# A change to a kernel

A Trainium2 kernel in raw Bass. Each change is traced through the code before it is run; then its result is given, and at the end why.

## The kernel

This version passes the check below. Parts that the changes do not touch are left out, as marked.

~~~python
from contextlib import ExitStack
import concourse.bass as bass
from concourse import mybir
ALU = mybir.AluOpType
ACT = mybir.ActivationFunctionType
F32 = mybir.dt.float32
I32 = mybir.dt.int32
I16 = mybir.dt.int16
AX_X = mybir.AxisListType.X
N, E, D = 6250, 100000, 160
S, V = 64, 32
P = 128
NT = -(-N // P)
# ... lines 14 to 16 left out
REST = P * EM
NLAST = E - REST - P
# ... lines 19 to 25 stand in the diff
OFF_BUCKET = 64 * P
HC = 4
RING = 4
ROUNDS = EC // (RING * HC)
# ... lines 30 to 33 left out
SLOT_OPS = 11
ROW_D = dict(w=40, a16=0, a10=16, a8=26, sh=34, dl=38, idx=39)
ROW_S = dict(w=71, a64=0, sh=64, dl=69, idx=70)
LAYERS = [
    dict(aw=385, xw=450, col=ROW_D["a16"], by_act=1, wn=192, rows=ROW_D, nout=161),
    dict(aw=384, xw=450, col=ROW_D["a10"], by_act=1, wn=192, rows=ROW_D, nout=320),
    dict(aw=480, xw=544, col=ROW_S["a64"], by_act=3, wn=224, rows=ROW_S, nout=192),
    dict(aw=384, xw=450, col=ROW_D["a8"], by_act=2, wn=192, rows=ROW_D, nout=161),
]
VM0, COUNT, CROSS = 96, 384, 384
PAIR_STEP = ROW_D["w"]
PAIR_ROWS = PAIR_STEP + ROW_D["sh"]
NC_IDENT, NC_TRI, NC_IOTA, NC_ONES, NC_BUCKET, NC_STEP = 0, 128, 256, 384, 512, 512 + NT
# ... lines 47 to 58 left out
def gnn_kernel(nc, A, out):
    with ExitStack() as ctx:
        sem = lambda name: ctx.enter_context(nc.semaphore(name))
        rows_d = nc.dram_tensor("rows_by_dst", (SLOTS, ROW_D["w"]), F32).ap()
        rows_s = nc.dram_tensor("rows_by_src", (SLOTS, ROW_S["w"]), F32).ap()
        table = nc.dram_tensor("node_table", (NT * P, D), F32).ap()
# ... lines 65 to 68 left out
        top = [0]
        def cut(*shape):
            n = 1
            for s in shape:
                n *= s
            off = top[0]
            top[0] += n
            assert top[0] <= TOTAL, (top[0], TOTAL)
            v = arena[:, off:off + n]
            if len(shape) == 2:
                v = v.rearrange("p (a b) -> p a b", b=shape[1])
            elif len(shape) == 3:
                v = v.rearrange("p (a b c) -> p a b c", b=shape[1], c=shape[2])
            elif len(shape) == 4:
                v = v.rearrange("p (a b c d) -> p a b c d", b=shape[1], c=shape[2], d=shape[3])
            return v
        const = cut(NCONST)
        ident = const[:, NC_IDENT:NC_IDENT + P]
        tri = const[:, NC_TRI:NC_TRI + P]
        iota = const[:, NC_IOTA:NC_IOTA + P]
# ... lines 89 to 117 left out
        top[0] = work_base
        vec_sq, vec_norm = cut(EC, 3), cut(3, EC)
        top[0] = work_base
# ... lines 121 to 124 left out
        top[0] = TOTAL - keep
# ... lines 126 to 129 left out
        for L, c in enumerate(LAYERS):
# ... lines 131 to 133 left out
            b["agg"] = cut(NT, c["aw"])
            b["w1"] = {0: lambda: cut(128), 1: lambda: cut(2, 100), 2: lambda: cut(64), 3: lambda: cut(128)}[L]()
            b["w2"] = cut(c["wn"] if L == 1 else 2 * c["wn"])
            if L == 3:
                b["wmid"] = cut(128)
# ... lines 139 to 141 left out
            b["om"] = cut(3, c["nout"])
            if L == 2:
# ... lines 144 to 163 stand in the diff
            b["hTv"] = [cut(P) for _ in range(2)]
            b["u"] = [cut(352) for _ in range(2)]
            b["utmp"] = [cut(320) for _ in range(2)]
            b["sk"] = [cut(192) for _ in range(2)]
            b["scal"] = [cut(8) for _ in range(2)]
            top[0] = rings
            b["_pad"] = cut(2 * D + 4 * P + 2 * 352 + 2 * 320 + 2 * 192 + 16)
            b["aggS"] = [cut(c["aw"]) for _ in range(2)]
            if L == 2:
                b["aTA"] = [cut(P) for _ in range(2)]
            b["aTB"] = [cut(4, P) for _ in range(2)]
# ... lines 175 to 180 stand in the diff
                assert top[0] <= KEPT
                top[0] = rings + 2 * D + 4 * P + 2 * 352 + 2 * 320 + 2 * 192 + 16
                st16, st10, st8, st4 = ([cut(CC, w) for _ in range(2)] for w in (16, 10, 8, 4))
                pay_d = [cut(CC, ROW_D["w"]) for _ in range(2)]
                adr = [cut(CC).bitcast(I32) for _ in range(2)]
                pay_rest = cut(2, ROW_D["w"])
                assert top[0] <= rings + 8000
            B.append(b)
        B[2]["ws"] = arena[:, B[2]["agg_off"] + 20000:B[2]["agg_off"] + 21280].rearrange("p (a b) -> p a b", b=640)
        bank = ctx.enter_context(nc.psum_tensor("bank", [P, 8, 512], F32))
# ... lines 191 to 196 stand in the diff
        x_in = sem("x_in")
        weights_in = sem("weights_in")
# ... lines 199 to 216 left out
        rows_in = [sem(f"rows_in{i}") for i in range(4)]
        gath_in = [sem(f"gath_in{i}") for i in range(4)]
        prod_free = sem("prod_free")
        turned, turned_sb, hidden1, hidden1_sb, hidden2, hidden_sb = (
            sem(n) for n in ("turned", "turned_sb", "hidden1", "hidden1_sb", "hidden2", "hidden_sb"))
        e_scaled, dot_step = sem("e_scaled"), sem("dot_step")
        w_ready, first_products, copies_done, x_ready = sem("w_ready"), sem("first_products"), sem("copies_done"), sem("x_ready")
# ... lines 224 to 247 left out
        def weight_loads(L):
# ... lines 249 to 287 left out
            if L == 0:
                for g in range(2):
                    at = PAIR_STEP * g + c["col"]
                    r.append((b["w1"][at:at + 16, 64 * g:64 * g + 64], A["L0_gnn_Wfc1"]))
                    r.append((hi[64 * g:64 * g + 64, 192:384], A["L0_gnn_Wfc2"]))
            if L == 1:
                for g in range(2):
                    at = PAIR_STEP * g + c["col"]
# ... lines 296 to 301 left out
            if L == 3:
                for g in range(2):
                    at = PAIR_STEP * g + c["col"]
# ... lines 305 to 310 left out
        def first_round(L, part):
            at = 0
            for l in range(L + 1):
                for name, n in (("pre", IN_PRE[l - 1] if l else 0), ("edges", IN_EDGES[l] if l < 2 else 0),
# ... lines 315 to 317 left out
                    at += n
        def stage_of(L, k):
            return 4 * L + k - 1
        tile_at = lambda t: bass.ds(X0 + t * D, D)
        x_tile = lambda t: arena[:, tile_at(t)]
        def agg_tile(L, t):
            return arena[:, bass.ds(B[L]["agg_off"] + t * LAYERS[L]["aw"], LAYERS[L]["aw"])]
        def out_count(upto, s):
            tiles = NT - NT // 2 if s == 0 else NT // 2
            return sum(16 * tiles * (2 if L == 2 else 1) for L in range(upto))
# ... lines 328 to 334 stand in the diff
        mask_off = sq_off + NT
        ln_rstd_off = mask_off + 2 * NT + 3 * NT
        ln_bias_off = ln_rstd_off + NT
        def arena_col(off, t):
            return arena[:, off + t:off + t + 1] if isinstance(t, int) else arena[:, bass.ds(t + off, 1)]
        @block.sync
        def _(sp):
# ... lines 342 to 352 left out
            for name, at, w in (("edge_attr_16", ROW_D["a16"], 16), ("edge_attr_10", ROW_D["a10"], 10),
                                ("edge_attr_8", ROW_D["a8"], 8), ("edge_attr_4", ROW_D["sh"], 4)):
                sp.dma_start(pay_rest[:, 0, at:at + w], A[name][REST:REST + P, :]).then_inc(rest_in, 16)
                sp.dma_start(pay_rest[0:NLAST, 1, at:at + w], A[name][REST + P:E, :]).then_inc(rest_in, 16)
# ... lines 357 to 386 left out
            def load_payload(r, s):
# ... lines 388 to 390 left out
                col = r * (RING * HC) + HC * s
# ... lines 392 to 402 left out
            for L, c in enumerate(LAYERS):
# ... lines 404 to 415 left out
                def store(t, s, k):
                    sp.wait_ge(u_ready, k + 2)
                    sp.dma_start(table[bass.ds(t * P, P), :], b["u"][s][:, 0:D]).then_inc(table_out[s], 16)
                    if L == 2:
                        sp.dma_start(skip_dram[bass.ds(t * P, P), :], b["u"][s][:, 160:352]).then_inc(table_out[s], 16)
# ... lines 421 to 443 left out
                if L == 0:
                    sp.wait_ge(prefilled_s, 16 * -(-(SLOTS * ROW_S["w"] // P) // 2048))
                stage(sp, stage_of(L, 2))
                R = rows_s if L == 2 else rows_d
                w = c["rows"]["w"]
                per_quad = R.rearrange("(q p u) w -> p q (u w)", p=P, u=4)
                def load(q, s, k):
                    sp.wait_ge(x_ready, k)
                    sp.wait_ge(copies_done, k)
                    sp.dma_start(b["rows"][s].rearrange("p a b -> p (a b)"), per_quad[:, q, :] if isinstance(q, int) else
# ... lines 454 to 460 stand in the diff
                if moving:
                    load_iteration(0, first_round(L, "edges"))
                    with sp.Fori(1, moving) as i:
# ... lines 464 to 471 stand in the diff
                if L == 2:
                    def fetch(t, s, k):
                        if k is not None:
                            sp.wait_ge(o_y, k)
                        sp.dma_start(b["sk"][s], skip_dram[bass.ds(t * P, P), :]).then_inc(skip_in[s], 16)
# ... lines 477 to 488 left out
        def _(pool):
# ... lines 490 to 492 left out
            def scatter_rows(i, s):
                pool.wait_ge(payload_ready, i * 2 + (s + 1))
                pool.sem_inc(pool_steps, 1)
                for j in range(CC):
                    pool.indirect_dma_start(
                        out=rows_d, out_offset=bass.IndirectOffsetOnAxis(ap=adr[s][:, j:j + 1], axis=0),
                        in_=pay_d[s][:, j, :], in_offset=None).then_inc(scattered[s], 16)
            def scatter_rest():
                pool.wait_ge(rest_in, 16 * 8)
                pool.sem_inc(pool_steps, 1)
                pool.wait_ge(rest_ready, 1)
                pool.sem_inc(pool_steps, 1)
# ... lines 505 to 508 left out
            def send(s, j, r):
                last = isinstance(r, int) and r == ROUNDS - 1 and s == RING - 1
                if last and j > 1:
                    return
                n = (P, NLAST)[j] if last else P
                if j == 0:
                    pool.wait_ge(payload_in[s], r * 32 + (48 if last else 32))
                    pool.sem_inc(pool_steps, 1)
                w = ROW_S["w"]
                pool.indirect_dma_start(
                    out=rows_s, out_offset=bass.IndirectOffsetOnAxis(ap=pay_s[s].bitcast(I32)[0:n, j, w:w + 1], axis=0),
                    in_=pay_s[s][0:n, j, 0:w], in_offset=None).then_inc(sent[s], 16)
# ... lines 521 to 530 left out
            for L, c in enumerate(LAYERS):
                b = B[L]
                first = [b["w1"], b["w2"]] + ([b["wmid"]] if L == 3 else []) + [b["ws"], b["pv"], b["oa"], b["om"]] + ([b["oc"]] if L == 2 else [])
# ... lines 534 to 537 left out
                if L == 0:
                    pool.wait_ge(prefilled_d, 16 * -(-(SLOTS * ROW_D["w"] // P) // 2048))
                    pool.sem_inc(pool_steps, 1)
# ... lines 541 to 547 left out
                else:
# ... lines 549 to 553 left out
                        send_rounds(first_round(L, "pre"), IN_PRE[L - 1])
                    if L == 2:
# ... lines 556 to 586 stand in the diff
                if L == 2:
                    def take(t, s, k):
# ... lines 589 to 596 left out
        def _(act):
            act.wait_ge(const_in, 16)
            def load_chunk(k, s):
                for name, st in (("edge_attr_16", st16), ("edge_attr_10", st10), ("edge_attr_8", st8), ("edge_attr_4", st4)):
                    w = A[name].shape[1]
                    act.dma_start(st[s].rearrange("p c w -> p (c w)"),
                                  A[name][0:REST, :].rearrange("(p c) w -> p (c w)", c=EM)[:, bass.ds(k * (CC * w), CC * w)]).then_inc(stage_in[s], 16)
            def fill(i, s, more=True):
                k = i * 2 + s
                cols = bass.ds(k * CC, CC)
# ... lines 607 to 618 left out
                act.activation(pay_[:, :, r["sh"]:r["sh"] + 4], st4[s], ACT.Copy).then_inc(payload_ready, 1)
# ... lines 620 to 631 left out
            for L, c in enumerate(LAYERS):
# ... lines 633 to 650 left out
                def normed(t, s, k):
                    act.wait_ge(hT_ready, k)
                    act.activation(b["h"][s], x_tile(t), ACT.Relu, bias=arena_col(ln_bias_off, t),
                                   scale=arena_col(ln_rstd_off, t)).then_inc(h_ready, 1)
                def second(t, s, k):
                    act.wait_ge(f_ready, k)
                    act.activation(b["utmp"][s], bank[:, f_bank(L, s) + 1, 0:320], ACT.Copy, scale=arena_col(nv_off + NT, t)).then_inc(f_tmp, 1)
                NB = NT * L
                if L == 0:
# ... lines 660 to 662 left out
                    act.activation(pay_rest[:, :, r["dl"]:r["dl"] + 1], low_d[:, EM:EM + 2].rearrange("p (c o) -> p c o", o=1), ACT.Copy).then_inc(rest_ready, 1)
# ... lines 664 to 683 left out
                    for t in range(NT - 3, NT):
                        second(t, t % 2, NB + t + 1)
# ... lines 686 to 752 stand in the diff
                    act.activation(b["aggS"][s], agg_tile(L, t), ACT.Copy, scale=arena_col(recip_off, t) if L == 0 else 1.0).then_inc(agg_st, 1)
                def after(t, s, k):
                    if L == 1:
                        act.wait_ge(o_ready, k)
                        act.activation(b["utmp"][s][:, 0:160], bank[:, 4 + s, 160:320], ACT.Copy, scale=arena_col(mask_off + NT, t)).then_inc(o_tmp, 1)
# ... lines 758 to 780 left out
        def _(pe):
            pe.sem_inc(hT_ready, 2)
            pe.sem_inc(agg_T, 2)
# ... lines 784 to 789 left out
            for L, c in enumerate(LAYERS):
# ... lines 791 to 803 left out
                def turn_h(s, k):
                    pe.wait_ge(h_ready, k)
                    pe.transpose(bank[0:96, s, P:2 * P], b["h"][s][:, 64:160], ident)
                    pe.transpose(bank[0:64, s, 0:P], b["h"][s][:, 0:64], ident).then_inc(hT_ready, 1)
# ... lines 808 to 828 left out
                        turn_h(1 - s, i * 2 + (NB + s + 2))
                        mix(s, i * 2 + (NB + s + 1), i * 2 + (NB + s + 1))
# ... lines 831 to 908 stand in the diff
                    a = b["aggS"][s]
                    if L == 2:
                        pe.transpose(bank[0:96, 2 * s, 0:P], a[:, CROSS:CROSS + 96], ident)
                    for v in range(4):
                        ins = pe.transpose(bank[0:96, 2 * s + 1, P * v:P * (v + 1)], a[:, 96 * v:96 * v + 96], ident)
# ... lines 914 to 941 left out
        def _(dve):
            step = Count(dve_step)
# ... lines 944 to 951 stand in the diff
            dve.sem_inc(node_x, 2)
            dve.memset(idx_d[:, EM:ES], OFF_BUCKET).then_inc(off_set, 1)
# ... lines 954 to 962 left out
            for o, (idx, addr, low, landed) in enumerate(((idx_d, addr_d, low_d, idx_in), (idx_s, addr_s, low_s, idx_s_in))):
# ... lines 964 to 971 left out
                def count(k, buf):
                    dve.tensor_scalar(buf[:, 0:EC], bucket[:, 0:EC], bval(k), 0.0, ALU.is_equal, ALU.add,
                                      accum_out=totals[:, bass.ds(k, 1)]).then_inc(dve_step, 1)
# ... lines 975 to 1000 left out
                def chunk_slots(k, s):
                    cols, at = bass.ds(k * CC, CC), lambda n: k * SLOT_OPS + n + 1
# ... lines 1003 to 1051 left out
            half = (NT + 1) // 2
# ... lines 1053 to 1060 left out
            for L, c in enumerate(LAYERS):
                b = B[L]
                xw, wn = c["xw"], c["wn"]
# ... lines 1064 to 1139 left out
                def finish(t, s, k, kout, ks):
# ... lines 1141 to 1144 left out
                    if L == 1:
                        dve.wait_ge(f_tmp, ks)
                        dve.scalar_tensor_tensor(out=u[:, 0:320], in0=f[:, 0:320], scalar=arena_col(nv_off, t), in1=b["utmp"][s],
                                                 op0=ALU.mult, op1=ALU.add).then_inc(u_ready, 1)
                    elif L == 2:
                        dve.tensor_copy(u[:, 0:352], f[:, 0:352]).then_inc(u_ready, 1)
                    else:
                        dve.tensor_scalar(u[:, 0:320], f[:, 0:320], arena_col(nv_off, t), None, ALU.mult).then_inc(u_ready, 1)
                    if L != 2:
                        dve.wait_ge(u_ready, k + 2)
                        dve.tensor_tensor(x_tile(t), x_tile(t), u[:, 160:320], ALU.add)
# ... lines 1156 to 1160 left out
                with dve.Fori(0, NT // 2 - 1) as i:
                    for s in range(2):
                        evacuate(1 - s, i * 2 + (NB + s + 4))
# ... lines 1164 to 1191 stand in the diff
                    if L == 2:
# ... lines 1193 to 1230 stand in the diff
                if L == 0:
                    counts = b["agg"][:, :, COUNT]
# ... lines 1233 to 1240 left out
                def result(t, s, k, ks, kk, k_skip):
# ... lines 1242 to 1244 left out
                    if L in (0, 3):
                        sc = b["scal"][s][:, 0:1]
                        dve.tensor_scalar(sc, o[:, 0:1], arena_col(sq_off, t), None, ALU.mult).then_inc(dve_step, 1)
                        dve.wait_ge(dve_step, ks)
                        dve.scalar_tensor_tensor(out=xt, in0=o[:, 1:161], scalar=sc, in1=xt, op0=ALU.mult, op1=ALU.add).then_inc(node_x, 1)
                    if L == 1:
                        dve.wait_ge(o_tmp, kk)
                        dve.scalar_tensor_tensor(out=u[:, 0:160], in0=o[:, 0:160], scalar=arena_col(mask_off, t), in1=b["utmp"][s][:, 0:160],
                                                 op0=ALU.mult, op1=ALU.add).then_inc(dve_step, 1)
                        dve.wait_ge(dve_step, ks)
                        dve.tensor_tensor(xt, xt, u[:, 0:160], ALU.add).then_inc(node_x, 1)
                    if L == 2:
                        dve.wait_ge(skip_in[s], k_skip)
                        dve.tensor_tensor(u[:, 0:192], o[:, 0:192], b["sk"][s], ALU.add).then_inc(o_y, 1)
# ... lines 1259 to 1261 left out
                        dve.tensor_tensor(u[:, 256:352].rearrange("p (v m) -> p v m", m=3), u[:, 96:192].rearrange("p (v m) -> p v m", m=3),
                                          gt[:, 64:96].unsqueeze(2).to_broadcast([P, 32, 3]), ALU.mult).then_inc(dve_step, 1)
                        dve.wait_ge(dve_step, ks)
                        dve.tensor_tensor(xt, xt, u[:, 192:352], ALU.add).then_inc(node_x, 1)
# ... lines 1266 to 1290 left out
~~~

## The check

Each version is built for the chip and then run in the instruction-level simulator with its race detector on. The run must end, and the outputs must be finite and agree with the reference within bounds. A version can fail by a data race, a semaphore race, a deadlock, NaN or inf, wrong values, a read of memory that it has not written, or a refusal by the build. The simulator fills memory that was never written with NaN and refuses most reads of bytes that still belong to an earlier tile.

## Change 1, to the kernel above

~~~diff
--- before.py
+++ after.py
@@ -19,7 +19,7 @@
 PAIRS = -(-((E + NT * 255) // 256) // 8) * 8
 QUADS = PAIRS // 2
 ITERS = PAIRS // 8
-SLOTS = (QUADS + 2) * 512
+SLOTS = (QUADS + 3) * 512
 CC = 30
 CHUNKS = EM // CC
 ES = (CHUNKS + 1) * CC
@@ -144,20 +144,21 @@
                 b["oc"] = cut(c["nout"])
             rings = top[0]
             b["rows"] = [cut(4, c["rows"]["w"]) for _ in range(4)]
-            b["gath"] = [cut(2, D) for _ in range(4)]
-            b["X"] = [cut(2, c["xw"]) for _ in range(2)]
-            b["S"] = [cut(2, P) for _ in range(2)]
-            b["esh"] = [cut(2, 3, V) for _ in range(2)]
-            b["dot"] = [cut(2, V) for _ in range(2)]
+            b["gath"] = [cut(4, D) for _ in range(4)]
+            b["X"] = [cut(4, c["xw"]) for _ in range(2)]
+            b["S"] = [cut(4, P) for _ in range(2)]
+            b["esh"] = [cut(4, 3, V) for _ in range(2)]
+            b["dot"] = [cut(4, V) for _ in range(2)]
             if L == 2:
-                b["cA"], b["cB"] = ([cut(2, 3, V) for _ in range(4)] for _ in range(2))
-                b["cC"] = [cut(2, 3, V) for _ in range(2)]
+                b["cA"], b["cB"] = ([cut(4, 3, V) for _ in range(2)] for _ in range(2))
+                b["cC"] = [cut(4, 3, V) for _ in range(2)]
             else:
-                b["E0"] = [cut(2, D) for _ in range(4)]
+                b["E0"] = [cut(4, D) for _ in range(2)]
             b["tT"] = [cut(4 if L == 2 else 2, P) for _ in range(2)]
             b["hT"] = [cut(4 if L == 1 else 2, P) for _ in range(2)]
             if L == 3:
                 b["h1T"] = [cut(2, P) for _ in range(2)]
+            rings_end = top[0]
             top[0] = rings
             b["h"] = [cut(D) for _ in range(2)]
             b["hTs"] = [cut(P) for _ in range(2)]
@@ -175,6 +176,7 @@
             if L in (0, 1, 3):
                 top[0] = max(top[0], rings + 8000)
             b["ws"] = cut(2, 640) if L != 2 else None
+            top[0] = max(top[0], rings_end)
             assert L > 1 or top[0] <= KEPT
             if L == 0:
                 addr_d, low_d, idx_s = cut(ES).bitcast(I32), cut(ES), cut(ES).bitcast(I32)
@@ -191,6 +193,14 @@
         onehot_p = bank[:, 2:5, :].rearrange("p a b -> p (a b)")[:, 0:NT * (CC + 1)].rearrange("p (k c) -> p k c", c=CC + 1)
         bucket_p = bank[:, 5, 0:NT]
         f_bank = lambda L, s: 6 + s if L == 0 else 4 + 2 * s
+        def w_bank(s):
+            return bank[:, 2 + 2 * s:4 + 2 * s, :].rearrange("p g (v w) -> p v g w", v=2)
+        def turn_bank(u, n=1):
+            return bank[:, 0, P * u:P * (u + n)]
+        def hidden_bank(u, n=1):
+            return bank[:, 1, P * u:P * (u + n)]
+        def hidden2_bank(u, n=1):
+            return bank[:, 0, 256 + P * u:256 + P * (u + n)]
         stage_end, front_end = sem("stage_end"), sem("front_end")
         const_in = sem("const_in")
         idx_in, idx_s_in, off_set, zero_set = sem("idx_in"), sem("idx_s_in"), sem("off_set"), sem("zero_set")
@@ -328,7 +338,7 @@
         def rows_base(L, q):
             return L * (ITERS + (1 if q < 2 else 0))
         def gath_base(L, s):
-            return L * (2 * ITERS + (1 if s == 0 else 0))
+            return L * (ITERS + (1 if s == 0 else 0))
         nv_off = X0 + NT * D
         recip_off = nv_off + 3 * NT
         sq_off = recip_off + NT
@@ -454,7 +464,7 @@
                                  per_quad[:, bass.ds(q, 1), :].rearrange("p a b -> p (a b)")).then_inc(rows_in[s], 16)
                 def load_iteration(i, r):
                     for s in range(4):
-                        load(i * 4 + s, s, i * 8 + ((PAIRS + 1) * L + 2 * s + 2))
+                        load(i * 4 + s, s, i * 4 + ((QUADS + 1) * L + s + 1))
                         if r is not None:
                             load_payload(r, s)
                 moving = IN_EDGES[L] if L < 2 else 0
@@ -464,8 +474,8 @@
                         load_iteration(i, i + first_round(L, "edges"))
                 with sp.Fori(moving, ITERS) as i:
                     load_iteration(i, None)
-                for s in range(2):
-                    load(QUADS + s, s, (PAIRS + 1) * L + 2 * (QUADS + s) + 2)
+                for s in range(3 if L == 3 else 2):
+                    load(QUADS + s, s, (QUADS + 1) * L + QUADS + s + 1)
                 stage(sp, stage_of(L, 3))
                 if L < 2:
                     load_rounds(first_round(L, "post"), IN_POST[L])
@@ -556,31 +566,29 @@
                         for s in range(RING):
                             pool.wait_ge(sent[s], 16 * HC * ROUNDS - (16 * (HC - 2) if s == RING - 1 else 0))
                 stage(pool, stage_of(L, 2))
-                def gather(rs, q, s, k_rows, k_free):
-                    pool.wait_ge(rows_in[q], k_rows)
+                def gather(s, k_rows, k_free, r):
+                    pool.wait_ge(rows_in[s], k_rows)
                     pool.sem_inc(pool_steps, 1)
                     pool.wait_ge(prod_free, k_free)
                     pool.sem_inc(pool_steps, 1)
-                    for g in range(2):
-                        u = 2 * (rs % 2) + g
+                    for u in range(4):
                         col = c["rows"]["idx"]
                         pool.indirect_dma_start(
-                            out=b["gath"][s][:, g, :], out_offset=None, in_=table,
-                            in_offset=bass.IndirectOffsetOnAxis(ap=b["rows"][q].bitcast(I32)[:, u, col:col + 1], axis=0),
+                            out=b["gath"][s][:, u, :], out_offset=None, in_=table,
+                            in_offset=bass.IndirectOffsetOnAxis(ap=b["rows"][s].bitcast(I32)[:, u, col:col + 1], axis=0),
                         ).then_inc(gath_in[s], 16)
+                        if r is not None:
+                            send(s, u, r)
                 def gather_iteration(i, r):
-                    for k in range(8):
-                        gather(k, k // 2, k % 4, i * 16 + 16 * (rows_base(L, k // 2) + 1), i * 8 + ((PAIRS + 1) * L + k + 1))
-                        if r is not None:
-                            for j in range(HC // 2):
-                                send(k // 2, HC // 2 * (k % 2) + j, r)
+                    for s in range(4):
+                        gather(s, i * 16 + 16 * (rows_base(L, s) + 1), i * 4 + ((QUADS + 1) * L + s + 1), r)
                 moving = IN_EDGES[L] if L < 2 else 0
                 if moving:
                     with pool.Fori(0, moving) as i:
                         gather_iteration(i, i + first_round(L, "edges"))
                 with pool.Fori(moving, ITERS) as i:
                     gather_iteration(i, None)
-                gather(0, 0, 0, 16 * (rows_base(L, 0) + ITERS + 1), (PAIRS + 1) * L + PAIRS + 1)
+                gather(0, 16 * (rows_base(L, 0) + ITERS + 1), (QUADS + 1) * L + QUADS + 1, None)
                 stage(pool, stage_of(L, 3))
                 if L < 2:
                     send_rounds(first_round(L, "post"), IN_POST[L])
@@ -686,67 +694,73 @@
                 stage(act, stage_of(L, 2))
                 def act_turn(par, kt):
                     act.wait_ge(turned, kt)
-                    rowsn, cols = (ROW_S["w"], 512) if L == 2 else (PAIR_ROWS, 256)
-                    act.activation(b["tT"][par][0:rowsn, :, :], bank[0:rowsn, 0, 0:cols].rearrange("p (a b) -> p a b", b=P),
-                                   ACT.Copy).then_inc(turned_sb, 1)
+                    tT = b["tT"][par]
+                    if L == 2:
+                        act.activation(tT[0:ROW_S["w"], :, :], turn_bank(0, 4)[0:ROW_S["w"], :].rearrange("p (a b) -> p a b", b=P), ACT.Copy).then_inc(turned_sb, 1)
+                    else:
+                        act.activation(tT[0:PAIR_ROWS, :, :], turn_bank(0, 2)[0:PAIR_ROWS, :].rearrange("p (a b) -> p a b", b=P),
+                                       ACT.Copy).then_inc(turned_sb, 1)
                 def act_hidden(par, kh):
                     act.wait_ge(hidden1, kh)
+                    first = hidden_bank(0, 2).rearrange("p (a b) -> p a b", b=P)
                     if L == 0:
-                        act.activation(b["hT"][par], bank[:, 1, 0:256].rearrange("p (a b) -> p a b", b=P), ACT.Silu, scale=0.25).then_inc(hidden_sb, 1)
+                        act.activation(b["hT"][par], first, ACT.Silu, scale=0.25).then_inc(hidden_sb, 1)
                     elif L == 1:
-                        act.activation(b["hT"][par][0:100, :, :], bank[0:100, 1, :].rearrange("p (a b) -> p a b", b=P), ACT.Silu).then_inc(hidden_sb, 1)
+                        act.activation(b["hT"][par][0:100, :, :], hidden_bank(0, 4)[0:100, :].rearrange("p (a b) -> p a b", b=P), ACT.Silu).then_inc(hidden_sb, 1)
                     elif L == 2:
-                        act.activation(b["hT"][par], bank[:, 1, 0:256].rearrange("p (a b) -> p a b", b=P), ACT.Relu).then_inc(hidden_sb, 1)
+                        act.activation(b["hT"][par], first, ACT.Relu).then_inc(hidden_sb, 1)
                     else:
-                        act.activation(b["h1T"][par], bank[:, 1, 0:256].rearrange("p (a b) -> p a b", b=P), ACT.Gelu_apprx_tanh,
-                                       scale=8.0 ** -0.5).then_inc(hidden1_sb, 1)
+                        act.activation(b["h1T"][par], first, ACT.Gelu_apprx_tanh, scale=8.0 ** -0.5).then_inc(hidden1_sb, 1)
                 def act_hidden2(par, kh):
                     act.wait_ge(hidden2, kh)
-                    act.activation(b["hT"][par], bank[:, 1, 256:512].rearrange("p (a b) -> p a b", b=P), ACT.Gelu_apprx_tanh,
+                    act.activation(b["hT"][par], hidden2_bank(0, 2).rearrange("p (a b) -> p a b", b=P), ACT.Gelu_apprx_tanh,
                                    scale=0.125).then_inc(hidden_sb, 1)
-                def act_scale(n, i):
-                    gs, q = n % 4, (n // 2) % 4
-                    act.wait_ge(gath_in[gs], i * 64 + 32 * (gath_base(L, gs) + 1 + n // 4))
+                def act_scale(q, i, k_free):
+                    s, gs = q % 2, q % 4
+                    act.wait_ge(gath_in[gs], i * 64 + 64 * (gath_base(L, gs) + 1 + q // 4))
+                    act.wait_ge(prod_free, k_free)
                     sh = c["rows"]["sh"]
-                    for g in range(2):
-                        G = b["gath"][gs][:, g, :]
-                        col = lambda m: b["rows"][q][:, 2 * (n % 2) + g, sh + m:sh + m + 1]
+                    for u in range(4):
+                        G = b["gath"][gs][:, u, :]
+                        col = lambda m: b["rows"][gs][:, u, sh + m:sh + m + 1]
                         if L == 2:
-                            act.activation(b["cA"][gs][:, g, 2, :], G[:, 64:96], ACT.Copy, scale=col(1))
-                            ins = act.activation(b["cB"][gs][:, g, 0, :], G[:, 128:160], ACT.Copy, scale=col(1))
+                            act.activation(b["cA"][s][:, u, 2, :], G[:, 64:96], ACT.Copy, scale=col(1))
+                            ins = act.activation(b["cB"][s][:, u, 0, :], G[:, 128:160], ACT.Copy, scale=col(1))
                         else:
-                            ins = act.activation(b["E0"][gs][:, g, :], G, ACT.Copy, scale=col(0))
+                            ins = act.activation(b["E0"][s][:, u, :], G, ACT.Copy, scale=col(0))
                     ins.then_inc(e_scaled, 1)
                 by_act = c["by_act"]
-                def act_last(n, kp):
-                    act.wait_ge(first_products, kp)
-                    s, q = n % 2, (n // 2) % 4
-                    for g in range(2):
+                def act_last(q, k):
+                    act.wait_ge(first_products, k)
+                    for u in range(4):
                         for m in range(3 - by_act, 3):
                             sh = c["rows"]["sh"] + m + (0 if L == 2 else 1)
                             v = VM0 + 96 * m
-                            ins = act.activation(b["X"][s][:, g, v:v + 64], b["X"][s][:, g, c["xw"] - 64:c["xw"]], ACT.Copy,
-                                                 scale=b["rows"][q][:, 2 * (n % 2) + g, sh:sh + 1])
+                            ins = act.activation(b["X"][q % 2][:, u, v:v + 64], b["X"][q % 2][:, u, c["xw"] - 64:c["xw"]], ACT.Copy,
+                                                 scale=b["rows"][q][:, u, sh:sh + 1])
                     ins.then_inc(copies_done, 1)
-                QB, PB = (QUADS + 2) * L, (PAIRS + 1) * L
+                QB, PB = (QUADS + 2) * L, (QUADS + 1) * L
                 act_turn(0, QB + 1)
                 act_turn(1, QB + 2)
                 act_hidden(0, QB + 1)
                 if L == 3:
                     act_hidden2(0, 1)
                 act_hidden(1, QB + 2)
-                act_scale(0, 0)
+                if L == 3:
+                    act_turn(0, QB + 3)
+                    act_hidden2(1, 2)
+                    act_hidden(0, QB + 3)
+                act_scale(0, 0, PB + 3)
+                ahead = 3 if L == 3 else 2
                 with act.Fori(0, ITERS) as i:
                     for q in range(4):
-                        act_last(2 * q, i * 8 + (PB + 2 * q + 1))
-                        act_scale(2 * q + 1, i)
-                        act_turn(q % 2, i * 4 + (QB + q + 3))
+                        act_last(q, i * 4 + (PB + q + 1))
+                        act_turn((q + ahead) % 2, i * 4 + (QB + q + ahead + 1))
+                        act_scale(q + 1, i, i * 4 + (PB + q + 4))
                         if L == 3:
-                            act_hidden2((q + 1) % 2, i * 4 + (q + 2))
-                        act_last(2 * q + 1, i * 8 + (PB + 2 * q + 2))
-                        act_scale(2 * q + 2, i)
-                        act_hidden(q % 2, i * 4 + (QB + q + 3))
-                act_last(0, PB + PAIRS + 1)
+                            act_hidden2(q % 2, i * 4 + (q + 3))
+                        act_hidden((q + ahead) % 2, i * 4 + (QB + q + ahead + 1))
+                act_last(0, PB + QUADS + 1)
                 stage(act, stage_of(L, 3))
                 def take(t, s, k):
                     act.wait_ge(agg_T, k)
@@ -831,78 +845,89 @@
                 mix(0, NB + NT, NB + NT)
                 stage(pe, stage_of(L, 2))
                 wn = c["wn"]
-                QB, PB = (QUADS + 2) * L, (PAIRS + 1) * L
-                def turn(q, par, k_rows, k_bank):
+                QB, PB = (QUADS + 2) * L, (QUADS + 1) * L
+                def turn(q, k_rows, k_bank):
                     pe.wait_ge(rows_in[q], k_rows)
                     if k_bank is not None:
                         pe.wait_ge(turned_sb, k_bank)
                     rows = b["rows"][q]
                     if L == 2:
                         for u in range(4):
-                            ins = pe.transpose(bank[0:ROW_S["w"], 0, P * u:P * u + P], rows[:, u, :], ident)
+                            ins = pe.transpose(turn_bank(u)[0:ROW_S["w"], :], rows[:, u, :], ident)
                     else:
                         flat = rows.rearrange("p a b -> p (a b)")
                         for v in range(2):
-                            ins = pe.transpose(bank[0:PAIR_ROWS, 0, P * v:P * v + P],
+                            ins = pe.transpose(turn_bank(v)[0:PAIR_ROWS, :],
                                                flat[:, 2 * PAIR_STEP * v:2 * PAIR_STEP * v + PAIR_ROWS], ident)
                     ins.then_inc(turned, 1)
                 def first_layer(par, k_turned, k_bank):
                     pe.wait_ge(turned_sb, k_turned)
                     if k_bank is not None:
-                        pe.wait_ge(hidden_sb, k_bank)
+                        pe.wait_ge(hidden1_sb if L == 3 else hidden_sb, k_bank)
                     tT = b["tT"][par]
                     if L == 2:
                         for g in range(2):
-                            ins = pe.matmul(bank[64 * g:64 * g + 64, 1, 0:256], b["w1"][0:ROW_S["w"], :],
+                            ins = pe.matmul(hidden_bank(0, 2)[64 * g:64 * g + 64, :], b["w1"][0:ROW_S["w"], :],
                                             tT[0:ROW_S["w"], g:4:2, :], start=True, stop=True, tile_position=(0, 64 * g))
                     elif L == 1:
                         for u in range(4):
-                            ins = pe.matmul(bank[0:100, 1, P * u:P * u + P], b["w1"][0:PAIR_ROWS, u % 2, :],
+                            ins = pe.matmul(hidden_bank(u)[0:100, :], b["w1"][0:PAIR_ROWS, u % 2, :],
                                             tT[0:PAIR_ROWS, u // 2, :], start=True, stop=True)
                     else:
-                        ins = pe.matmul(bank[:, 1, 0:256], b["w1"][0:PAIR_ROWS, :], tT[0:PAIR_ROWS, :, :], start=True, stop=True)
+                        ins = pe.matmul(hidden_bank(0, 2), b["w1"][0:PAIR_ROWS, :], tT[0:PAIR_ROWS, :, :], start=True, stop=True)
                     ins.then_inc(hidden1, 1)
-                def second_layer(par, k):
+                def second_layer(par, k, k_bank):
                     pe.wait_ge(hidden1_sb, k)
+                    pe.wait_ge(turned_sb, k_bank)
                     for v in range(2):
-                        ins = pe.matmul(bank[:, 1, 256 + P * v:256 + P * v + P], b["wmid"], b["h1T"][par][:, v, :], start=True, stop=True)
+                        ins = pe.matmul(hidden2_bank(v), b["wmid"], b["h1T"][par][:, v, :], start=True, stop=True)
                     ins.then_inc(hidden2, 1)
-                def edge_weights(rp, par, s, k_hidden, k_free):
+                def edge_weights(par, k_hidden, k_free):
                     pe.wait_ge(hidden_sb, k_hidden)
                     pe.wait_ge(prod_free, k_free)
-                    if L == 1:
+                    for v in range(2):
                         for g in range(2):
-                            ins = pe.matmul(bank[:, 2 + s, wn * g:wn * g + wn], b["hT"][par][0:100, 2 * rp + g, :], b["w2"][0:100, :],
-                                            start=True, stop=True)
-                    else:
-                        ins = pe.matmul(bank[:, 2 + s, 0:2 * wn], b["hT"][par][:, rp, :], b["w2"], start=True, stop=True)
+                            W = w_bank(par)[:, v, g, 0:wn]
+                            if L == 1:
+                                ins = pe.matmul(W, b["hT"][par][0:100, 2 * v + g, :], b["w2"][0:100, :], start=True, stop=True)
+                            else:
+                                half = slice(64 * g, 64 * g + 64)
+                                ins = pe.matmul(W, b["hT"][par][half, v, :], b["w2"][half, wn * g:wn * g + wn],
+                                                start=True, stop=True, tile_position=(64 * g, 0))
                     ins.then_inc(w_ready, 1)
-                def sums(s, k_x, k_free):
-                    pe.wait_ge(x_ready, k_x + 8)
-                    pe.wait_ge(copies_done, k_x + 8)
+                def sums(s, j, k_x, k_free):
+                    pe.wait_ge(x_ready, k_x)
+                    pe.wait_ge(copies_done, k_x)
                     pe.wait_ge(summed, k_free)
                     X, Sx = b["X"][s], b["S"][s]
                     for g in range(2):
-                        ins = pe.matmul(bank[:, 4 + 2 * s, 0:c["aw"]], Sx[:, g, :], X[:, g, 0:c["aw"]], start=g == 0, stop=g == 1)
+                        ins = pe.matmul(bank[:, 6 + j, 0:c["aw"]], Sx[:, 2 * j + g, :], X[:, 2 * j + g, 0:c["aw"]], start=g == 0, stop=g == 1)
                     ins.then_inc(sums_ready, 1)
-                turn(0, 0, 16 * (rows_base(L, 0) + 1), QB if L else None)
-                turn(1, 1, 16 * (rows_base(L, 1) + 1), QB + 1)
-                first_layer(0, QB + 1, QB if L else None)
+                def rows_count(q):
+                    return 16 * (rows_base(L, q % 4) + 1 + q // 4)
+                turn(0, rows_count(0), QB if L else None)
+                turn(1, rows_count(1), QB + 1)
+                first_layer(0, QB + 1, (QB if 0 < L < 3 else None))
                 if L == 3:
-                    second_layer(0, 1)
-                first_layer(1, QB + 2, QB + 1)
-                edge_weights(0, 0, 0, QB + 1, PB + 3)
+                    second_layer(0, 1, QB + 2)
+                    first_layer(1, QB + 2, 1)
+                    edge_weights(0, QB + 1, PB + 3)
+                    turn(2, rows_count(2), QB + 2)
+                    second_layer(1, 2, QB + 3)
+                    first_layer(0, QB + 3, 2)
+                else:
+                    first_layer(1, QB + 2, QB + 1)
+                    edge_weights(0, QB + 1, PB + 3)
+                ahead = 3 if L == 3 else 2
                 with pe.Fori(0, ITERS) as i:
                     for q in range(4):
-                        nq = (q + 2) % 4
-                        turn(nq, q % 2, i * 16 + 16 * (rows_base(L, nq) + (1 if q < 2 else 2)), i * 4 + (QB + q + 2))
+                        edge_weights((q + 1) % 2, i * 4 + (QB + q + 2), i * 4 + (PB + q + 4))
+                        turn((q + ahead) % 4, i * 16 + rows_count(q + ahead), i * 4 + (QB + q + ahead))
+                        sums(q % 2, 0, i * 4 + (PB + q + 5), i * 8 + (PAIRS * L + 2 * q + 1))
                         if L == 3:
-                            second_layer((q + 1) % 2, i * 4 + (q + 2))
-                        edge_weights(1, q % 2, 1, i * 4 + (QB + q + 1), i * 8 + (PB + 2 * q + 4))
-                        sums(0, i * 8 + (PB + 2 * q + 1), i * 8 + (PAIRS * L + 2 * q + 1))
-                        first_layer(q % 2, i * 4 + (QB + q + 3), i * 4 + (QB + q + 2))
-                        edge_weights(0, (q + 1) % 2, 0, i * 4 + (QB + q + 2), i * 8 + (PB + 2 * q + 5))
-                        sums(1, i * 8 + (PB + 2 * q + 2), i * 8 + (PAIRS * L + 2 * q + 2))
+                            second_layer(q % 2, i * 4 + (q + 3), i * 4 + (QB + q + 4))
+                        first_layer((q + ahead) % 2, i * 4 + (QB + q + ahead + 1), i * 4 + ((0 if L == 3 else QB) + q + ahead))
+                        sums(q % 2, 1, i * 4 + (PB + q + 5), i * 8 + (PAIRS * L + 2 * q + 2))
                 stage(pe, stage_of(L, 3))
                 def turn_sums(s, k):
                     pe.wait_ge(agg_st, k)
@@ -944,8 +969,8 @@
             def then(ins):
                 step.up(ins)
                 dve.wait_ge(dve_step, step.n)
-            dve.sem_inc(x_ready, 8)
-            dve.sem_inc(copies_done, 8)
+            dve.sem_inc(x_ready, 4)
+            dve.sem_inc(copies_done, 4)
             dve.sem_inc(prod_free, 4)
             dve.sem_inc(summed, 2)
             dve.sem_inc(u_ready, 2)
@@ -1164,28 +1189,30 @@
                         finish(i * 2 + (s + 2), s, i * 2 + (NB + s + 3), i * per + (out_count(L, s) + per), i * 2 + (s + 3))
                 finish(NT - 1, 0, NB + NT, out_count(L, 0) + per * (NT // 2), NT)
                 stage(dve, stage_of(L, 2))
-                QB, PB = (QUADS + 2) * L, (PAIRS + 1) * L
+                PB = (QUADS + 1) * L
                 rw = c["rows"]
-                def products(rp, q, gs, s, k_gath, k):
+                def products(gs, k_gath, k):
                     dve.wait_ge(gath_in[gs], k_gath)
+                    s = gs % 2
                     X, G, esh, dot = b["X"][s], b["gath"][gs], b["esh"][s], b["dot"][s]
-                    E0 = G if L == 2 else b["E0"][gs]
-                    W = bank[:, 2 + s, 0:2 * wn].rearrange("p (g w) -> p g w", w=wn)
-                    rows, onehot = b["rows"][q][:, 2 * rp:2 * rp + 2, :], b["S"][s]
+                    E0 = G if L == 2 else b["E0"][s]
+                    W = w_bank(s)
+                    rows, onehot = b["rows"][gs], b["S"][s]
                     sh1 = rw["sh"] + (0 if L == 2 else 1)
-                    sh = lambda m, n, w: rows[:, :, sh1 + m:sh1 + m + n].unsqueeze(3).to_broadcast([P, 2, n, w])
+                    sh = lambda m, n, w: rows[:, :, sh1 + m:sh1 + m + n].unsqueeze(3).to_broadcast([P, 4, n, w])
                     by_m = lambda a: a.rearrange("p g (m v) -> p g m v", m=3)
-                    w_m = lambda o: W[:, :, o:o + V].unsqueeze(2).to_broadcast([P, 2, 3, V])
+                    split = lambda a: a.rearrange("p (v g) w -> p v g w", g=2)
+                    w_m = lambda v, o: W[:, v, :, o:o + V].unsqueeze(2).to_broadcast([P, 2, 3, V])
                     e1 = by_m(G[:, :, 64:160])
                     ins = dve.tensor_tensor(esh, e1, sh(0, 3, V), ALU.mult)
                     if L == 2:
-                        cA, cB = b["cA"][gs], b["cB"][gs]
+                        cA, cB = b["cA"][s], b["cB"][s]
                         dve.tensor_tensor(cA[:, :, 0:2, :], e1[:, :, 1:3, :], sh(2, 2, V), ALU.mult)
                         ins = dve.tensor_tensor(cB[:, :, 1:3, :], e1[:, :, 0:2, :], sh(2, 2, V), ALU.mult)
                     ins.then_inc(dot_step, 1)
                     dve.wait_ge(w_ready, k)
                     w1e0 = X[:, :, xw - 64:xw]
-                    dve.tensor_tensor(w1e0, W[:, :, 64:128], G[:, :, 0:64], ALU.mult).then_inc(first_products, 1)
+                    dve.tensor_tensor(split(w1e0), W[:, :, :, 64:128], split(G[:, :, 0:64]), ALU.mult).then_inc(first_products, 1)
                     dve.wait_ge(dot_step, k * 2 - 1)
                     ins = dve.tensor_reduce(dot, esh.rearrange("p g m v -> p g v m"), AX_X, ALU.add)
                     dve.wait_ge(e_scaled, k)
@@ -1193,38 +1220,43 @@
                         ins = dve.tensor_tensor(b["cC"][s], cA, cB, ALU.subtract)
                     ins.then_inc(dot_step, 1)
                     Xv = by_m(X[:, :, VM0:VM0 + 288])
-                    dve.tensor_tensor(X[:, :, 0:64], W[:, :, 0:64], E0[:, :, 0:64], ALU.mult)
-                    dve.tensor_tensor(Xv[:, :, :, 64:96], w_m(128), by_m(E0[:, :, 64:160]), ALU.mult)
+                    dve.tensor_tensor(split(X[:, :, 0:64]), W[:, :, :, 0:64], split(E0[:, :, 0:64]), ALU.mult)
+                    for v in range(2):
+                        two = slice(2 * v, 2 * v + 2)
+                        dve.tensor_tensor(Xv[:, two, :, 64:96], w_m(v, 128), by_m(E0[:, two, 64:160]), ALU.mult)
                     dve.wait_ge(dot_step, k * 2)
-                    ins = dve.tensor_tensor(X[:, :, 64:96], W[:, :, 160:192], dot, ALU.mult)
-                    if L == 2:
-                        ins = dve.tensor_tensor(by_m(X[:, :, CROSS:CROSS + 96]), w_m(192), b["cC"][s], ALU.mult)
+                    ins = dve.tensor_tensor(split(X[:, :, 64:96]), W[:, :, :, 160:192], split(dot), ALU.mult)
+                    if L == 2:
+                        for v in range(2):
+                            two = slice(2 * v, 2 * v + 2)
+                            ins = dve.tensor_tensor(by_m(X[:, two, CROSS:CROSS + 96]), w_m(v, 192), b["cC"][s][:, two, :, :], ALU.mult)
                     ins.then_inc(prod_free, 1)
-                    ins = dve.tensor_tensor(onehot, iota.unsqueeze(1).to_broadcast([P, 2, P]),
-                                            rows[:, :, rw["dl"]:rw["dl"] + 1].to_broadcast([P, 2, P]), ALU.is_equal)
+                    ins = dve.tensor_tensor(onehot, iota.unsqueeze(1).to_broadcast([P, 4, P]),
+                                            rows[:, :, rw["dl"]:rw["dl"] + 1].to_broadcast([P, 4, P]), ALU.is_equal)
                     if c["by_act"] < 3:
                         n = 3 - c["by_act"]
                         dve.wait_ge(first_products, k)
-                        ins = dve.tensor_tensor(Xv[:, :, 0:n, 0:64], w1e0.unsqueeze(2).to_broadcast([P, 2, n, 64]), sh(0, n, 64), ALU.mult)
+                        ins = dve.tensor_tensor(Xv[:, :, 0:n, 0:64], w1e0.unsqueeze(2).to_broadcast([P, 4, n, 64]), sh(0, n, 64), ALU.mult)
                     ins.then_inc(x_ready, 1)
                 def add(s, tile, k_sums, k_prev):
                     dve.wait_ge(sums_ready, k_sums)
                     dve.wait_ge(summed, k_prev)
                     a = agg_tile(L, tile)
-                    sm = bank[:, 4 + 2 * s, 0:c["aw"]]
+                    sm = bank[:, 6 + s, 0:c["aw"]]
                     dve.tensor_tensor(a, a, sm, ALU.add).then_inc(summed, 1)
                 brow = bucket_rows[1 if L == 2 else 0]
                 def iteration(i):
-                    for r in range(8):
-                        n = r + 1
-                        products(n % 2, (n // 2) % 4, n % 4, n % 2,
-                                 i * 64 + 32 * (gath_base(L, n % 4) + 1 + n // 4), i * 8 + (PB + n + 1))
-                        tile = dve.value_load(brow[0:1, bass.ds(i * 8 + r, 1)], min_val=0, max_val=NT - 1)
-                        add(r % 2, tile, i * 8 + (PAIRS * L + r + 1), i * 8 + (PAIRS * L + r + 2))
+                    for q in range(4):
+                        n = q + 1
+                        products(n % 4, i * 64 + 64 * (gath_base(L, n % 4) + 1 + n // 4), i * 4 + (PB + n + 1))
+                        for j in range(2):
+                            r = 2 * q + j
+                            tile = dve.value_load(brow[0:1, bass.ds(i * 8 + r, 1)], min_val=0, max_val=NT - 1)
+                            add(j, tile, i * 8 + (PAIRS * L + r + 1), i * 8 + (PAIRS * L + r + 2))
                 if L == 0:
                     for s in range(2):
                         dve.memset(b["X"][s][:, :, COUNT:COUNT + 1], 1.0)
-                products(0, 0, 0, 0, 32 * (gath_base(L, 0) + 1), PB + 1)
+                products(0, 64 * (gath_base(L, 0) + 1), PB + 1)
                 with dve.Fori(0, ITERS) as i:
                     iteration(i)
                 stage(dve, stage_of(L, 3))
~~~

### Trace

1. The hunks, in order.
   - `SLOTS` becomes (QUADS+3)*512.
   - The rings `gath`, `X`, `S`, `esh`, `dot`, `cA/cB/cC` and `E0` go from 2 to 4 rows; `cA/cB/E0` drop from 4 slots to 2. `rings_end` is recorded, and `top` is raised to it after `ws`.
   - New views: `w_bank` (banks 2-5), `turn_bank` (bank 0), `hidden_bank` (bank 1), `hidden2_bank` (bank 0, columns 256-511).
   - `gath_base` now counts quads.
   - SP row loads wait per quad, with a third tail load at L 3.
   - Pool gathers four rows per step, with sends between them.
   - ACT and PE run one quad per trip, with L 3 three ahead; `edge_weights` is split into 64-row tiles, and sums use banks 6 and 7.
   - `x_ready` and `copies_done` start at 4. DVE products take four rows.

2. Constants. NT=49, so PAIRS is 112495//256=439 rounded up to a multiple of 8, which is 440, QUADS=220, ITERS=55, SLOTS=223*512. `per_quad` has quads 0..222; the largest load is QUADS+2=222, in bounds. The prefill wait counts are 18 pieces for dst (35680/2048) and 31 for src (63332/2048), from the same formula. The prefill loop itself is not printed.

3. Ring space. L0 in floats: rows 640, gath 2560, X 3600, S 1024, esh 768, dot 256, E0 1280, tT 512, hT 512, in all 11152. `ws` sits at or after rings+8000, so it can now share bytes with `esh`, `dot` and `E0`; the old ring, about 7048, ended below it. Does anything still need `ws` in stage 2? At L 2 `ws` lies inside the aggregate (`agg_off + 20000`), which stage 2 accumulates into, so its use there ends before stage 2. The uses at the other layers are DVE's weight preparation, and at L 1 also PE's transposes and products of the loaded weights, before `front` or `stage_of(L, 1)`; those lines are left out. The raise to `rings_end` keeps `addr_d`, `low_d` and `idx_s` clear. TOTAL and KEPT are not printed, so no full total can be formed; the L 2 ring is 13936.

4. DVE counts. `prod_free` starts at 4 and gains QUADS+1=221 per layer, matching PB. Edge weights n wait PB+n+3, which is 4+PB+(n-1): products n-2 are done, and bank pair n%2 is free. For n=0 it is met at once; n=1 (trip q=0) waits PB+4; n=220 (i=54, q=3) waits 216+PB+7=PB+223. All agree.

5. Rows. Load q waits `x_ready` and `copies_done` at PB+q+1, so products and copies of q-4 are done. Gather and scale of the slot precede through `gath_in` and `e_scaled`. PE's last L 3 trip turns q=6, slot 2, `rows_count(6)`=16*(base+2), plus i*16 with i=54: 16*(base+56). Slot 2 gets 55 loop loads plus the third tail load. At L 0-2 the last turn is slot 1, also supplied by a tail load. `rows_base` gives slots 0 and 1 the extra count for earlier layers; slot 2's extra load is only in the last layer.

6. Gathers. Each increments `gath_in[s]` by 64. Gather n waits PB+n+1 on `prod_free`, so products n-4 are over. The tail gather makes slot 0 reach 64*(base+56), which scale and products 220 wait for: 54*64+64*(base+2). Four DMAs share one semaphore, but waits ask for the full 64, and the next four cannot start before those products. Sends keep slot s and j=0..3 in order; `send(s, 0, r)` waits for the payload that SP issues right after row load s. The inner wait of `load_payload` is left out.

7. E0 with two slots: can ACT overwrite a slot DVE reads? Scale q+1 waits `prod_free` PB+q+4, products q-1 complete, the previous user of that slot. At L 2 the `cA-cB` subtraction also precedes that increment. Closed.

8. X and S with two slots. Products q+1 overwrite X[(q+1)%2], read by sums of q-1. DVE finished `add(1, ...)` of trip q-1, which waited `sums_ready` for those, before starting trip q. The ACT copies ended before those sums through `copies_done`. Sums q wait PB+q+5=4+PB+(q+1): products q and copies q done.

9. Bank 0 at L 3. `turn` writes it while ACT may still read `hidden2_bank`; its own wait for the bank is only `turned_sb`. Does that collide? The Trainium PSUM page says two engines in one bank and quadrant collide whatever the columns. Trip q first runs `edge_weights`, waiting `hidden_sb` QB+q+2, the ACT read of second layer q+1, the latest one issued before this turn. In the prologue, `turn(2, ...)` follows a wait at QB+1, and only second layer 0 has run. Conversely, `second_layer` waits `turned_sb` for the newest turn: QB+2, QB+3, then QB+q+4. Both directions are ordered.

10. Bank 1. First layer idx q+3 at L 3 waits `hidden1_sb` i*4+q+3, the read of idx q+2; prologue waits 1 and 2 fit. Only L 3 increments that semaphore, so the zero base is right. Other layers wait `hidden_sb` QB+q+2 before idx q+2.

11. Row tiles. `w_bank` puts g in bank 2+2s+g and v at column 256v; wn≤224 fits. The PSUM page warns that different row tiles may not write one bank together. Tile (0,0) goes to g=0's bank and (64,0) to g=1's, so they never share. Operands both start at partition 64g. The old full-K product implies block-diagonal `w2`; taking the diagonal blocks gives the same sums. The second `start` in a bank clears bits, not data.

12. Shapes. `split(w1e0)` is [P,2,2,64], matching W; `w_m(v,o)` is [P,2,3,32], matching `Xv[:, two, :, 64:96]`. Each instruction has at most one PSUM input. The scalar broadcasts use [P,4,n,w]. `COUNT` is still set for all four rows.

13. Deadlock, L 3. PE: turns, first 0, second 0, first 1, weights 0, turn 2, second 1, first 2. ACT: turn 0, turn 1, hidden 0, hidden2 0, hidden 1, turn 2, hidden2 1, hidden 2. Each wait finds its producer earlier. In trip q, ACT copies q, turns q+3, scales q+1, then hidden2 q+2 and hidden q+3; PE issues them compatibly, and sums q need only copies q. DVE products q+1 need weights q+1, first in PE's trip. At L 0-2 the order likewise closes. Reuse of `hT`, `h1T` and `tT` follows PE's program order, whose matmuls complete in order.

14. Weighing. No fault is found. The riskiest access is bank 0 shared by turns and the second hidden layer, closed by `pe.wait_ge(hidden_sb, k_hidden)` and `pe.wait_ge(turned_sb, k_bank)`. Unprinted space limits and the lifetime of `ws` leave some doubt. The forecast is a pass.

Verdict before the run: it passes the check (chance of passing: 77 in 100).

### Result

The version passed the check. It also gave the right result on a Trainium2 chip.

## Why change 1 passed

A near version failed with a data race:

~~~text
PsumBankConflict: PSUM bank conflict (core 0): Activation READ(bank) and the earlier PE WRITE(bank) both use PSUM bank 4, partitions 0-31, and nothing orders them: the earlier instruction is PE instruction #210 and engine Activation is only synchronized with PE instructions through #206.
Prior Instruction I-4867 :  PE Matmult out=[dt.float32@bank_set+2304:[[4096, 128], [1, 192]]] in=[dt.float32@arena_set+3350291:[[51900, 64], [1, 192]], dt.float32@arena_set+3362247:[[51900, 64], [1, 128]]] start_tensor_calc=True stop_tensor_calc=True tile_size=(64, 128) tile_position=(64, 0)  update:S[w_ready]++1
[cut]
~~~

From that version to this one (the hunks that bear on the fault; 9 others are left out):

~~~diff
--- before.py
+++ after.py
@@ -194,16 +194,12 @@
         bucket_p = bank[:, 5, 0:NT]
         f_bank = lambda L, s: 6 + s if L == 0 else 4 + 2 * s
-        flat_bank = bank.rearrange("p a b -> p (a b)")
-        HALVES = 768
-        def halves(at):
-            return flat_bank[:, at:at + 2 * HALVES].rearrange("p (a w) -> p a w", w=HALVES)[:, :, 0:256]
         def w_bank(s):
-            return flat_bank[:, 256 * s:256 * s + 4 * HALVES].rearrange("p (u w) -> p u w", w=HALVES)
+            return bank[:, 2 + 2 * s:4 + 2 * s, :].rearrange("p g (v w) -> p v g w", v=2)
         def turn_bank(u, n=1):
-            at = 512 + HALVES * (u // 2) + P * (u % 2)
-            return flat_bank[:, at:at + P * n]
+            return bank[:, 0, P * u:P * (u + n)]
         def hidden_bank(u, n=1):
-            at = 2048 + HALVES * (u // 2) + P * (u % 2)
-            return flat_bank[:, at:at + P * n]
+            return bank[:, 1, P * u:P * (u + n)]
+        def hidden2_bank(u, n=1):
+            return bank[:, 0, 256 + P * u:256 + P * (u + n)]
         stage_end, front_end = sem("stage_end"), sem("front_end")
         const_in = sem("const_in")
@@ -893,5 +888,5 @@
                     for v in range(2):
                         for g in range(2):
-                            W = w_bank(par)[:, 2 * v + g, 0:wn]
+                            W = w_bank(par)[:, v, g, 0:wn]
                             if L == 1:
                                 ins = pe.matmul(W, b["hT"][par][0:100, 2 * v + g, :], b["w2"][0:100, :], start=True, stop=True)
~~~

The easiest place to break is a PSUM bank that PE writes while another engine reads it. `edge_weights(0, QB + 1, PB + 3)` waits only on `hidden_sb` and `prod_free`. It does not wait for ACT's read of the newer hidden layer, which `first_layer(1, QB + 2, QB + 1)` has just written.

That is harmless here because `w_bank` returns `bank[:, 2 + 2 * s:4 + 2 * s, :]`, banks 2 to 5, while `hidden_bank` is in bank 1. DVE's reads of the weights are ordered by `w_ready` and `prod_free`.

In the near version `w_bank` placed weight u at 256*s + 768*u. For s=0, u=3 that is 2304, which is bank 4 from column 256. Its `hidden_bank` began at 2048, also bank 4. The message shows that write at `bank_set+2304`, 192 columns, updating `w_ready`. Activation is ordered only through PE instruction #206. Numbers 207 to 210 fit the four weight matmuls issued after `first_layer`, so the reader is likely `act_hidden(1, QB + 2)`; the message does not name it.

The deciding rule is on the Trainium skill's PSUM page and is applied by the message: two engines in one bank and quadrant collide even at disjoint columns.

The trace in hindsight. Steps 10 and 11 decide it: the first hidden layer in bank 1, weights in "bank 2+2s+g", so the two never meet. The trace never asked directly whether ACT's hidden read can meet a weights write, and step 14 ranked bank 0 as riskiest instead; step 9's waits there recount correctly.

Recounted and right: 223 quads, ring totals 11152 and 13936, PB+223, and 16*(base+56).

Steps 2, 3 and 6 rested partly on left-out lines (the prefill loop, TOTAL and KEPT, the weight preparation, `load_payload`). Step 11's block-diagonal `w2` is an inference from the old full product. The passing run settles space and values; the chip run also gave the right result.

To carry over. When a change repacks PSUM views, compute the bank of every view as offset divided by 512 fp32. For each bank that PE writes and ACT reads, find the wait that orders that exact read, since disjoint columns of one bank do not help.
